# A change to a kernel

A Trainium2 kernel in Tile for eight cores. Each change is traced through the code before it is run; then its result is given, and at the end why.

## The inputs

From the reference program:

~~~python
kernel_name = 'mk_xattn_ffn_d2_seqx_r4_ba8db4'
~~~

The reference program's inputs, by name, type and shape, before any split over the cores:

~~~text
x: bfloat16 [4, 512, 512]
ctx_2048: bfloat16 [4, 512, 512]
mask_Bx1xS2_ff0: bfloat16 [4, 1, 512]
L0_ffn_Wsh_up: bfloat16 [2, 512, 256]
L0_ffn_Wsh_down: bfloat16 [2, 256, 512]
L0_ffn_Wrt_up: bfloat16 [16, 512, 256]
L0_ffn_Wrt_down: bfloat16 [16, 256, 512]
L0_ffn_W_router: bfloat16 [512, 16]
L1_xattn_Wq: bfloat16 [512, 2048]
L1_xattn_Wk: bfloat16 [512, 2048]
L1_xattn_Wv: bfloat16 [512, 2048]
L1_xattn_Wo: bfloat16 [2048, 512]
L1_ffn_W1: bfloat16 [2048, 512]
L1_ffn_W2: bfloat16 [512, 2048]
L1_ffn_W3: bfloat16 [2048, 512]
~~~

## The kernel

This version passes the check below.

~~~python
import functools
import numpy as np
import ml_dtypes
from concourse import bass, mybir
from concourse.libnrt import (
    TRN2_NUM_CORES_PER_NODE,
    PhysicalAddress,
    get_dma_mask_from_physical,
    logical_to_physical_core_id,
)
from concourse.kernels.custom_comms.operand import DstId, remote_transfer
F32 = mybir.dt.float32
I32 = mybir.dt.int32
BF = mybir.dt.bfloat16
AX = mybir.AxisListType
AL = mybir.AluOpType
AF = mybir.ActivationFunctionType
GROUPS = [list(range(8))]
NODE = TRN2_NUM_CORES_PER_NODE
PAIR_SPEC = ("core_a", "core_b")
ALL_SPEC = ("core_a", "core_b", "hbm")
def input_shard_spec():
    return {
        "x": (PAIR_SPEC, "hbm", None),
        "ctx_2048": (PAIR_SPEC, None, None),
        "mask_Bx1xS2_ff0": (PAIR_SPEC, None, None),
        "L1_xattn_Wk": (None, "hbm"),
        "L1_xattn_Wv": (None, "hbm"),
        "L1_ffn_W1": (ALL_SPEC, None),
        "L1_ffn_W2": (ALL_SPEC, None),
        "L1_ffn_W3": (ALL_SPEC, None),
    }
def _hadamard(n):
    h = np.array([[1.0]], dtype=np.float32)
    while h.shape[0] < n:
        h = np.block([[h, h], [h, -h]])
    return h
@functools.cache
def _same_arms():
    return [logical_to_physical_core_id(g, 0, trn_type="TRN2") for g in range(NODE)] == [
        logical_to_physical_core_id(g, 1, trn_type="TRN2") for g in range(NODE)
    ]
def _arm_target(arm, rank):
    lg = arm.logical % NODE
    tgt = lg - lg % 8 + rank
    phys = logical_to_physical_core_id(tgt, arm.node_id_4 & 1, trn_type="TRN2")
    mask = get_dma_mask_from_physical(arm.pa.phys, phys)
    pa = PhysicalAddress.from_phys(phys)
    return DstId(rid=pa.rid, pnc=pa.pnc), [e for e in range(16) if mask >> e & 1]
def kernel(tc, ins, outs):
    nc = tc.nc
    out = outs[0]
    n_arms = NODE if _same_arms() else 4 * NODE
    ident_d = nc.inline_tensor(np.eye(128, dtype=np.float32).astype(ml_dtypes.bfloat16), name="ident_b")
    had_d = nc.inline_tensor(_hadamard(128).astype(ml_dtypes.bfloat16), name="had128")
    sel = np.zeros((16, 16, 128), np.float32)
    for e in range(16):
        sel[e, e, :] = 1.0
    sel_d = nc.inline_tensor(sel.astype(ml_dtypes.bfloat16), name="sel16")
    from contextlib import ExitStack
    with ExitStack() as st:
        C = st.enter_context(tc.sbuf_pool(name="const", bufs=1))
        wk2 = st.enter_context(tc.sbuf_pool(name="work", bufs=2))
        wk4 = st.enter_context(tc.sbuf_pool(name="work4", bufs=4))
        OV = st.enter_context(tc.sbuf_pool(name="ov", bufs=1))
        turns = {}
        def ov(name, shape, dtype, off):
            return OV.tile(shape, dtype, name=name, tag="%s_%d" % (name, off), offset=off)
        def rot(name, shape, dtype, off, n, size):
            k = turns.get(name, 0)
            turns[name] = k + 1
            return OV.tile(shape, dtype, name=name, tag="%s_%d" % (name, k), offset=off + (k % n) * size)
        KB = 1024
        pmm = st.enter_context(tc.psum_pool(name="pmm", bufs=4))
        ptr = st.enter_context(tc.psum_pool(name="ptr", bufs=2))
        pac = st.enter_context(tc.psum_pool(name="pac", bufs=2))
        ET = mybir.EngineType
        st.enter_context(tc.manual_schedule(engines={ET.PE, ET.Pool, ET.SP}))
        early = ExitStack()
        early.enter_context(tc.manual_schedule(engines={ET.PE, ET.Pool, ET.SP, ET.Activation, ET.DVE}))
        x_bf = ov("x_bf", [128, 2, 512], BF, 90 * KB)
        nc.sync.dma_start(out=x_bf[:], in_=ins["x"][0].rearrange("(t p) f -> p t f", p=128))
        identb = C.tile([128, 128], BF, name="identb")
        nc.scalar.dma_start(out=identb[:], in_=ident_d[:])
        ctx = ov("ctx", [128, 4, 512], BF, 48 * KB)
        nc.sync.dma_start(out=ctx[:], in_=ins["ctx_2048"][0].rearrange("(t p) f -> p t f", p=128))
        wk_src = ins["L1_xattn_Wk"][:].rearrange("(c p) f -> p c f", p=128)
        wv_src = ins["L1_xattn_Wv"][:].rearrange("(c p) f -> p c f", p=128)
        Wk = [C.tile([128, 4, 512], BF, name="Wk%d" % i, tag="wkv%d" % i) for i in range(2)]
        Wv = [C.tile([128, 4, 512], BF, name="Wv%d" % i, tag="wkv%d" % (2 + i)) for i in range(2)]
        nc.sync.dma_start(out=Wk[0][:], in_=wk_src[:, :, 0:512])
        nc.sync.dma_start(out=Wk[1][:], in_=wk_src[:, :, 512:1024])
        nc.sync.dma_start(out=Wv[0][:], in_=wv_src[:, :, 0:512])
        nc.sync.dma_start(out=Wv[1][:], in_=wv_src[:, :, 512:1024])
        pid = nc.sync.partition_id()
        hb = nc.sync.snap(pid % 2)
        warm = C.tile([128, 512], BF, name="warm")
        nc.vector.memset(warm[:], 0.0)
        nhalf = C.tile([128, 1], F32, name="nhalf")
        nc.gpsimd.memset(nhalf[:], -0.5)
        ones2 = C.tile([2, 128], F32, name="ones2")
        nc.gpsimd.memset(ones2[:], 1.0)
        amall = C.tile([2, 8, 1], F32, name="amall")
        Kown = C.tile([128, 8, 512], BF, name="Kown")
        Vown = C.tile([128, 4, 1024], BF, name="Vown")
        Kpeer = C.tile([128, 8, 512], BF, name="Kpeer")
        Vpeer = C.tile([128, 4, 1024], BF, name="Vpeer")
        ccA = tc.collective(replica_groups=GROUPS, shared_outs=[amall[:], Kpeer[:], Vpeer[:]], sems=2)
        cc = ccA.__enter__()
        bias_b = ov("bias_b", [128, 512], BF, 114 * KB)
        nc.scalar.dma_start(out=bias_b[:], in_=ins["mask_Bx1xS2_ff0"][0, 0].partition_broadcast(128))
        def ln_a(xt):
            s6 = wk4.tile([128, 6], F32, name="s6")
            nc.vector.bn_stats(out=s6[:], in_=xt)
            mv = wk4.tile([128, 2], F32, name="mv")
            nc.vector.bn_aggr(out=mv[:], in_=s6[:])
            rs = wk4.tile([128, 1], F32, name="rs")
            ve = wk4.tile([128, 1], F32, name="ve")
            nc.vector.tensor_scalar(out=ve[:], in0=mv[:, 1:2], scalar1=1e-5, scalar2=None, op0=AL.add)
            nc.gpsimd.tensor_tensor(out=rs[:], in0=ve[:], in1=nhalf[:], op=AL.pow)
            return mv, rs
        def normed(xt, mr, dst):
            nc.vector.tensor_scalar(
                out=dst, in0=xt, scalar1=mr[0][:, 0:1], scalar2=mr[1][:], op0=AL.subtract, op1=AL.mult
            )
        def ln_pre(xt):
            mr = ln_a(xt)
            xn = wk2.tile([128, 512], BF, name="xn")
            normed(xt, mr, xn[:])
            return xn
        def transpose4(src, dst):
            pt = ptr.tile([128, 4, 128], BF, name="pt")
            for c in range(4):
                nc.tensor.transpose(pt[:, c, :], src[:, c * 128 : (c + 1) * 128], identb[:])
            nc.vector.tensor_copy(out=dst, in_=pt[:])
        def ln_post(xn, nm):
            xT = C.tile([128, 4, 128], BF, name="xT" + nm)
            transpose4(xn, xT[:])
            return xT
        pw_ = pac.tile([128, 512], F32, name="acc")
        for i in range(9):
            nc.tensor.matmul(pw_[:], lhsT=warm[:, 0:128], rhs=warm[:], start=True, stop=True)
        identf = C.tile([128, 128], F32, name="identf")
        nc.vector.tensor_copy(out=identf[:], in_=identb[:])
        y = ov("y", [128, 2, 512], F32, 60 * KB)
        am = C.tile([128, 2], F32, name="am")
        s6 = [wk4.tile([128, 6], F32, name="s6") for _ in range(2)]
        st_ = [
            (wk4.tile([128, 2], F32, name="mv"), wk4.tile([128, 1], F32, name="rs")) for _ in range(2)
        ]
        ve = [wk4.tile([128, 1], F32, name="ve") for _ in range(2)]
        for t in range(2):
            nc.vector.bn_stats(out=s6[t][:], in_=x_bf[:, t, :])
        for t in range(2):
            nc.vector.bn_aggr(out=st_[t][0][:], in_=s6[t][:])
        for t in range(2):
            nc.vector.tensor_scalar(out=ve[t][:], in0=st_[t][0][:, 1:2], scalar1=1e-5, scalar2=None, op0=AL.add)
            nc.gpsimd.tensor_tensor(out=st_[t][1][:], in0=ve[t][:], in1=nhalf[:], op=AL.pow)
        nc.vector.tensor_reduce(
            out=am[:, 1:2], in_=ctx[:], axis=AX.XY, op=AL.max, apply_absolute_value=True
        )
        for t in range(2):
            normed(x_bf[:, t, :], st_[t], y[:, t, :])
        nc.vector.tensor_reduce(out=am[:, 0:1], in_=y[:], axis=AX.XY, op=AL.max, apply_absolute_value=True)
        ctxT = ov("ctxT", [128, 4, 512], BF, 68 * KB)
        for c in range(4):
            pt = ptr.tile([128, 4, 128], BF, name="pt")
            for kt in range(4):
                nc.tensor.transpose(pt[:, kt, :], ctx[:, kt, c * 128 : (c + 1) * 128], identb[:])
            nc.scalar.copy(ctxT[:, c, :], pt[:].rearrange("p a b -> p (a b)"))
        def k_head(h):
            p = pmm.tile([128, 512], F32, name="mm")
            for c in range(4):
                nc.tensor.matmul(
                    p[:], lhsT=Wk[h // 4][:, c, (h % 4) * 128 : (h % 4 + 1) * 128], rhs=ctxT[:, c, :],
                    start=c == 0, stop=c == 3,
                )
            nc.scalar.copy(Kown[:, h, :], p[:])
        def v_part(i):
            hf, kt = i // 4, i % 4
            p = pmm.tile([128, 512], F32, name="mm")
            for c in range(4):
                nc.tensor.matmul(
                    p[:], lhsT=ctxT[:, c, kt * 128 : (kt + 1) * 128], rhs=Wv[hf][:, c, :],
                    start=c == 0, stop=c == 3,
                )
            nc.scalar.copy(Vown[:, kt, hf * 512 : (hf + 1) * 512], p[:])
        for h in range(3):
            k_head(h)
        pam = pac.tile([2, 128], F32, name="acc")
        nc.tensor.matmul(pam[:], lhsT=am[:], rhs=identf[:], start=True, stop=True)
        amloc = C.tile([2, 1], F32, name="amloc")
        nc.vector.tensor_reduce(out=amloc[:], in_=pam[:], axis=AX.X, op=AL.max)
        inc = cc.remote_dma_broadcast_einops(
            amall[:], amloc[:], remote_sem=cc.sems[0], repeat="R p f -> S p R f"
        )
        cc.wait_inc(cc.sems[0], inc, acquire=[amall[:]])
        xb = ov("xb", [128, 2, 512], F32, 64 * KB)
        for t in range(2):
            nc.gpsimd.tensor_tensor(out=xb[:, t, :], in0=x_bf[:, t, :], in1=bias_b[:], op=AL.add)
        k_head(3)
        gm = C.tile([2, 1], F32, name="gm")
        nc.vector.tensor_reduce(out=gm[:], in_=amall[:].rearrange("p a b -> p (a b)"), axis=AX.X, op=AL.max)
        gd = C.tile([2, 2], F32, name="gd")
        nc.vector.tensor_scalar(out=gd[:], in0=identf[0:2, 0:2], scalar1=gm[:, 0:1], scalar2=None, op0=AL.mult)
        pg = pac.tile([128, 2], F32, name="acc")
        nc.tensor.matmul(pg[:], lhsT=ones2[:], rhs=gd[:], start=True, stop=True)
        gb = C.tile([128, 2], F32, name="gb")
        nc.vector.tensor_scalar(out=gb[:], in0=pg[:], scalar1=1e-12, scalar2=None, op0=AL.max)
        rg = C.tile([128, 2], F32, name="rg")
        nc.vector.reciprocal(rg[:], gb[:])
        VK = float(2 ** 20 + 1)
        sv = C.tile([128, 2], F32, name="sv")
        nc.vector.tensor_scalar(out=sv[:], in0=rg[:], scalar1=448.0, scalar2=None, op0=AL.mult)
        inv = C.tile([128, 1], F32, name="inv")
        nc.vector.tensor_scalar(
            out=inv[:], in0=gb[:, 0:1], scalar1=gb[:, 1:2], scalar2=1.0 / (448.0 * 448.0), op0=AL.mult, op1=AL.mult
        )
        gate = ov("gate", [2, 18, 1024], BF, 0)
        nc.vector.tensor_copy(out=gate[:, :, 0], in_=amall[:, 0:1, 0].to_broadcast([2, 18]))
        wup, wdn = [], []
        def load_expert(i):
            u = rot("wu", [128, 4, 256], BF, 0, 8, 2 * KB)
            d = rot("wd", [128, 2, 512], BF, 16 * KB, 10, 2 * KB)
            srcu = ins["L0_ffn_Wsh_up"][i] if i < 2 else ins["L0_ffn_Wrt_up"][i - 2]
            srcd = ins["L0_ffn_Wsh_down"][i] if i < 2 else ins["L0_ffn_Wrt_down"][i - 2]
            nc.sync.dma_start(out=u[:], in_=srcu.rearrange("(c p) f -> p c f", p=128))
            nc.sync.dma_start(out=d[:], in_=srcd.rearrange("(c p) f -> p c f", p=128))
            wup.append(u)
            wdn.append(d)
        load_expert(0)
        Wr = C.tile([128, 4, 16], BF, name="Wr")
        nc.sync.dma_start(out=Wr[:], in_=ins["L0_ffn_W_router"][:].rearrange("(c p) f -> p c f", p=128))
        W13 = ov("W13", [128, 2, 2, 512], BF, 52 * KB)
        nc.sync.dma_start(out=W13[:, 0], in_=ins["L1_ffn_W1"][:].rearrange("(t p) f -> p t f", p=128))
        load_expert(1)
        nc.sync.dma_start(out=W13[:, 1], in_=ins["L1_ffn_W3"][:].rearrange("(t p) f -> p t f", p=128))
        W2 = ov("W2", [64, 2048], BF, 56 * KB)
        nc.sync.dma_start(out=W2[:], in_=ins["L1_ffn_W2"][:])
        had = C.tile([128, 128], BF, name="had")
        nc.sync.dma_start(out=had[:], in_=had_d[:])
        selt = C.tile([16, 16, 128], BF, name="selt")
        nc.sync.dma_start(out=selt[:], in_=sel_d[:])
        for i in range(2, 8):
            load_expert(i)
        Wq = C.tile([128, 2, 4, 1024], BF, name="Wq")
        wq_src = ins["L1_xattn_Wq"][:].rearrange("(c p) f -> p c f", p=128)
        for s, off in ((0, hb * 1024), (1, (1 - hb) * 1024)):
            nc.sync.dma_start(out=Wq[:, s], in_=wq_src[:, :, bass.ds(off, 1024)])
        ctxq = ov("ctxq", [128, 4, 512], BF, 72 * KB)
        xq = ov("xq", [128, 2, 512], BF, 92 * KB)
        M0 = float(1.5 * 2 ** 14)
        def q_scale(src, k):
            z = rot("qz", [128, 512], F32, 98 * KB, 3, 2 * KB)
            nc.scalar.activation(z[:], src, AF.Copy, scale=sv[:, k : k + 1])
            return z
        def q_pool(z):
            t1 = rot("qt", [128, 512], F32, 110 * KB, 2, 2 * KB)
            nc.scalar.mul(t1[:], z[:], VK)
            d = rot("qd", [128, 512], F32, 104 * KB, 3, 2 * KB)
            nc.gpsimd.tensor_tensor(out=d[:], in0=t1[:], in1=z[:], op=AL.subtract)
            nc.gpsimd.tensor_tensor(out=d[:], in0=t1[:], in1=d[:], op=AL.subtract)
            return d
        def q_dve(z):
            d = rot("qd", [128, 512], F32, 104 * KB, 3, 2 * KB)
            nc.vector.scalar_tensor_tensor(
                out=d[:], in0=z[:], scalar=VK, in1=z[:], op0=AL.mult, op1=AL.subtract
            )
            nc.vector.scalar_tensor_tensor(
                out=d[:], in0=z[:], scalar=VK, in1=d[:], op0=AL.mult, op1=AL.subtract
            )
            return d
        def q_fin(d, dst):
            nc.vector.tensor_scalar(out=dst, in0=d[:], scalar1=M0, scalar2=M0, op0=AL.add, op1=AL.subtract)
            nc.vector.tensor_scalar(out=dst, in0=dst, scalar1=448.0, scalar2=-448.0, op0=AL.min, op1=AL.max)
        xqT = ov("xqT", [128, 2, 4, 128], BF, 94 * KB)
        def q_round(z):
            return [
                lambda d: nc.vector.scalar_tensor_tensor(
                    out=d[:], in0=z[:], scalar=VK, in1=z[:], op0=AL.mult, op1=AL.subtract
                ),
                lambda d: nc.vector.scalar_tensor_tensor(
                    out=d[:], in0=z[:], scalar=VK, in1=d[:], op0=AL.mult, op1=AL.subtract
                ),
            ]
        def q_dve2(z0, z1, dst0, dst1):
            d = [rot("qd", [128, 512], F32, 104 * KB, 3, 2 * KB) for _ in range(2)]
            for k in range(2):
                for z_, d_ in ((z0, d[0]), (z1, d[1])):
                    q_round(z_)[k](d_)
            for d_, o in ((d[0], dst0), (d[1], dst1)):
                nc.vector.tensor_scalar(out=o, in0=d_[:], scalar1=M0, scalar2=M0, op0=AL.add, op1=AL.subtract)
            for o in (dst0, dst1):
                nc.vector.tensor_scalar(out=o, in0=o, scalar1=448.0, scalar2=-448.0, op0=AL.min, op1=AL.max)
        z3 = q_scale(ctx[:, 3, :], 1)
        zx = q_scale(y[:, 0, :], 0)
        d3 = q_pool(z3)
        k_head(4)
        z0 = q_scale(ctx[:, 0, :], 1)
        q_dve2(zx, z0, xq[:, 0, :], ctxq[:, 0, :])
        k_head(5)
        d2 = q_pool(q_scale(ctx[:, 2, :], 1))
        k_head(6)
        z1 = q_scale(ctx[:, 1, :], 1)
        k_head(7)
        v_part(0)
        v_part(1)
        q_fin(d3, ctxq[:, 3, :])
        transpose4(xq[:, 0, :], xqT[:, 0])
        zy = q_scale(y[:, 1, :], 0)
        q_dve2(z1, zy, ctxq[:, 1, :], xq[:, 1, :])
        v_part(2)
        v_part(3)
        q_fin(d2, ctxq[:, 2, :])
        v_part(4)
        x1 = C.tile([128, 2, 512], F32, name="x1")
        def l0_mm(t):
            p = pac.tile([128, 512], F32, name="acc")
            for n, c in enumerate((0, 3, 1, 2)):
                nc.tensor.matmul(p[:], lhsT=xqT[:, t, c, :], rhs=ctxq[:, c, :], start=n == 0, stop=n == 3)
            nc.vector.scalar_tensor_tensor(
                out=x1[:, t, :], in0=p[:], scalar=inv[:, 0:1], in1=xb[:, t, :], op0=AL.mult, op1=AL.add
            )
        xn0 = [None, None]
        l0_mm(0)
        mr = ln_a(x1[:, 0, :])
        transpose4(xq[:, 1, :], xqT[:, 1])
        xn0[0] = wk2.tile([128, 512], BF, name="xn")
        normed(x1[:, 0, :], mr, xn0[0][:])
        v_part(5)
        l0_mm(1)
        xn0[1] = ln_pre(x1[:, 1, :])
        v_part(6)
        v_part(7)
        for arm in tc.SwitchCoreId([mybir.EngineType.Pool], n=n_arms):
            dst, eng = _arm_target(arm, (arm.logical % 8) ^ 1)
            eng = eng[: len(eng) // 2 * 2]
            half = len(eng) // 2
            kv_inc = 2 * half
            tr = []
            for es, s_, d_ in ((eng[:half], Kown, Kpeer), (eng[half:], Vown, Vpeer)):
                tr.append(
                    remote_transfer(
                        dst_ids=[dst], dma_engine_mask=sum(1 << e for e in es),
                        remote_sem=cc.sems[1].sem,
                        src=s_[:].rearrange("p a b -> p (a b)"), dst=d_[:].rearrange("p a b -> p (a b)"),
                    )
                )
            cc.remote_dma_fused(tr)
        cc.wait_inc(cc.sems[1], kv_inc, acquire=[Kpeer[:], Vpeer[:]])
        ccA.__exit__(None, None, None)
        wsend = ov("wsend", [128, 3, 1024], BF, 84 * KB)
        def w13_T(w):
            pt = ptr.tile([128, 4, 2, 128], BF, name="pt")
            for c in range(4):
                for hh in range(2):
                    nc.tensor.transpose(pt[:, c, hh, :], W13[:, w, hh, c * 128 : (c + 1) * 128], identb[:])
            nc.scalar.copy(wsend[:, w, :], pt[:].rearrange("p a b c -> p (a b c)"))
        w2t = ov("w2t", [128, 1024], BF, 96 * KB)
        def w2_T():
            pt = ptr.tile([128, 16, 64], BF, name="pt")
            for a in range(16):
                nc.tensor.transpose(pt[:, a, :], W2[:, a * 128 : (a + 1) * 128], identb[0:64, 0:64])
            nc.scalar.copy(w2t[:], pt[:].rearrange("p a b -> p (a b)"))
        gT = C.tile([16, 256], BF, name="gT")
        gates = {}
        def router(t):
            pl = ptr.tile([128, 16], F32, name="pt")
            for c in range(4):
                nc.tensor.matmul(pl[:], lhsT=xT0[t][:, c, :], rhs=Wr[:, c, :], start=c == 0, stop=c == 3)
            lg = wk2.tile([128, 16], F32, name="lg")
            nc.vector.tensor_copy(out=lg[:], in_=pl[:])
            m8 = wk2.tile([128, 8], F32, name="m8")
            nc.vector.max(out=m8[:], in_=lg[:])
            nm = wk2.tile([128, 1], F32, name="nm")
            nc.vector.tensor_scalar(out=nm[:], in0=m8[:, 0:1], scalar1=-1.0, scalar2=None, op0=AL.mult)
            ex = wk2.tile([128, 16], F32, name="ex")
            sm = wk2.tile([128, 1], F32, name="sm")
            nc.scalar.activation(ex[:], lg[:], AF.Exp, bias=nm[:, 0:1], accum_out=sm[:])
            rsm = wk2.tile([128, 1], F32, name="rsm")
            nc.vector.reciprocal(rsm[:], sm[:])
            g1 = wk2.tile([128, 16], F32, name="g1")
            nc.vector.scalar_tensor_tensor(
                out=g1[:], in0=lg[:], scalar=m8[:, 1:2], in1=ex[:], op0=AL.is_ge, op1=AL.mult
            )
            g2 = wk2.tile([128, 16], BF, name="g2")
            nc.vector.tensor_scalar(out=g2[:], in0=g1[:], scalar1=rsm[:, 0:1], scalar2=None, op0=AL.mult)
            gates[t] = g2
        def gate_T(t):
            pgt = ptr.tile([16, 128], BF, name="pt")
            nc.tensor.transpose(pgt[:], gates[t][:], identb[:])
            nc.vector.tensor_copy(out=gT[:, t * 128 : (t + 1) * 128], in_=pgt[:])
        gbc = ov("gbc", [128, 16, 256], BF, 98 * KB)
        yacc = [pac.tile([128, 512], F32, name="acc") for _ in range(2)]
        mids, ups = {}, {}
        def up_part(i, t):
            if t == 0:
                ups[i] = pmm.tile([128, 2, 256], F32, name="mm")
            p = ups[i]
            for j in range(2):
                for c in range(4):
                    nc.tensor.matmul(
                        p[:, j, t * 128 : (t + 1) * 128], lhsT=wup[i][:, c, j * 128 : (j + 1) * 128],
                        rhs=xT0[t][:, c, :], start=c == 0, stop=c == 3,
                    )
            if t == 1 and i > 2:
                up_act(i)
        def up_act(i):
            if True:
                p = ups[i]
                m = rot("mid", [128, 2, 256], BF, 36 * KB, 6, KB)
                nc.scalar.activation(m[:], p[:], AF.Gelu)
                mids[i] = m
        def gate_bc(e):
            pgb = ptr.tile([128, 2, 256], F32, name="pt")
            for q in range(2):
                nc.tensor.matmul(pgb[:, q, :], lhsT=selt[:, e + q, :], rhs=gT[:], start=True, stop=True)
            nc.scalar.copy(gbc[:, e : e + 2, :], pgb[:])
        def gate_mul(i):
            mg = rot("midg", [128, 2, 256], BF, 64 * KB, 12, KB)
            for j in range(2):
                nc.vector.tensor_tensor(out=mg[:, j, :], in0=mids[i][:, j, :], in1=gbc[:, i - 2, :], op=AL.mult)
            mids[i] = mg
        def moe_down(i, t):
            for j in range(2):
                nc.tensor.matmul(
                    yacc[t][:], lhsT=mids[i][:, j, t * 128 : (t + 1) * 128], rhs=wdn[i][:, j, :],
                    start=(i == 0 and j == 0), stop=(i == 17 and j == 1),
                )
        LAG, HOLD = 3, 8
        xT0 = [ln_post(xn0[0], "b0"), None]
        router(0)
        up_part(0, 0)
        up_part(1, 0)
        up_part(2, 0)
        xT0[1] = ln_post(xn0[1], "b1")
        router(1)
        up_part(0, 1)
        up_part(1, 1)
        up_part(2, 1)
        for i in range(3):
            up_act(i)
        early.close()
        fw = [ov("fw%d" % i, [128, 16, 64], F32, (76 + 4 * i) * KB) for i in range(2)]
        def fwht_w2():
            for hf in range(2):
                p = ptr.tile([128, 512], F32, name="pt")
                nc.tensor.matmul(p[:], lhsT=had[:], rhs=w2t[:, hf * 512 : (hf + 1) * 512], start=True, stop=True)
                nc.scalar.mul(
                    fw[0][:, hf * 8 : (hf + 1) * 8, :].rearrange("p a b -> p (a b)"), p[:],
                    float(1.0 / np.sqrt(2048.0)),
                )
            cur = 0
            for s in range(4):
                h = 1 << s
                src = fw[cur][:].rearrange("p (g two h) d -> p g two (h d)", two=2, h=h)
                if s < 3:
                    dst = fw[1 - cur][:].rearrange("p (g two h) d -> p g two (h d)", two=2, h=h)
                else:
                    dst = wsend[:, 2, :].rearrange("p (g two hd) -> p g two hd", two=2, hd=h * 64)
                nc.gpsimd.tensor_tensor(out=dst[:, :, 0, :], in0=src[:, :, 0, :], in1=src[:, :, 1, :], op=AL.add)
                nc.gpsimd.tensor_tensor(
                    out=dst[:, :, 1, :], in0=src[:, :, 0, :], in1=src[:, :, 1, :], op=AL.subtract
                )
                cur = 1 - cur
        CUTS = ((0, 4), (4, 6), (6, 8))
        fin = [C.tile([128, 8, 256], BF, name="fin%d" % i, tag="wkv%d" % i) for i in range(3)]
        fin34 = C.tile([128, 2, 8, 128], BF, name="fin34", tag="wkv3")
        fin = [f[:] for f in fin] + [fin34[:, 0], fin34[:, 1]]
        junk = C.tile([128, 2], F32, name="junk")
        Wo = ov("Wo", [128, 2, 8, 512], BF, 48 * KB)
        wo_src = ins["L1_xattn_Wo"][:]
        for i in range(2, 18 + LAG):
            if i < 18:
                if i == 3:
                    gate_T(0)
                    gate_T(1)
                if i % 2 == 1:
                    gate_bc(i - 3)
                if i > 2:
                    up_part(i, 0)
                    up_part(i, 1)
                if i == 17:
                    nc.scalar.activation(junk[:, 0:1], mids[17][:, 0, 0:1], AF.Exp)
            if i == 3:
                w2_T()
            if i == 4:
                fwht_w2()
            if i in (6, 7):
                w13_T(i - 6)
            if 3 <= i <= 18:
                gate_mul(i - 1)
            if i >= LAG:
                moe_down(i - LAG, 0)
                if i - LAG < HOLD:
                    moe_down(i - LAG, 1)
            if i >= LAG and i - LAG + 8 < 18:
                load_expert(i - LAG + 8)
            if i == 12:
                for s, off in ((0, hb * 1024), (1, (1 - hb) * 1024)):
                    nc.sync.dma_start(
                        out=Wo[:, s], in_=wo_src[bass.ds(off, 1024), :].rearrange("(c p) f -> p c f", p=128)
                    )
        x2 = C.tile([128, 2, 512], F32, name="x2")
        nc.vector.tensor_tensor(out=x2[:, 0, :], in0=yacc[0][:], in1=x1[:, 0, :], op=AL.add)
        xn1 = [ln_pre(x2[:, 0, :])]
        for i in range(HOLD, HOLD + 6):
            moe_down(i, 1)
        xT1 = [ln_post(xn1[0], "c0"), None]
        for i in range(HOLD + 6, 18):
            moe_down(i, 1)
        nc.vector.tensor_tensor(out=x2[:, 1, :], in0=yacc[1][:], in1=x1[:, 1, :], op=AL.add)
        xn1.append(ln_pre(x2[:, 1, :]))
        wall = ov("wall", [128, 8, 3, 1024], BF, 0 * KB)
        ccB = tc.collective(
            replica_groups=GROUPS, shared_outs=[wall[:]] + fin, sems=5
        )
        cc = ccB.__enter__()
        inc = cc.remote_dma_broadcast_einops(
            wall[:].rearrange("p r w f -> p r (w f)"), wsend[:].rearrange("p w f -> p (w f)"),
            remote_sem=cc.sems[0], repeat="R p f -> S p R f",
        )
        cc.wait_inc(cc.sems[0], inc, acquire=[wall[:]])
        x3 = ov("x3", [128, 2, 512], F32, 88 * KB)
        qT = ov("qT", [128, 2, 16, 128], BF, 64 * KB)
        oT = ov("oT", [128, 2, 16, 128], BF, 72 * KB)
        SC = float(1.0 / np.sqrt(128.0))
        qp = {}
        def q_head(t, h):
            if h % 4 == 0:
                qp[t] = pmm.tile([128, 4, 128], F32, name="mm")
            p = qp[t]
            for c in range(4):
                nc.tensor.matmul(
                    p[:, h % 4, :], lhsT=Wq[:, h // 8, c, (h % 8) * 128 : (h % 8 + 1) * 128],
                    rhs=xT1[t][:, c, :], start=c == 0, stop=c == 3,
                )
            if h % 4 == 3:
                nc.scalar.mul(qT[:, t, h - 3 : h + 1, :], p[:], SC)
        pns, pTs, pos = {}, {}, {}
        def scores(t, h):
            Kt = (Kown if h < 8 else Kpeer)[:, h % 8, :]
            p = pmm.tile([128, 512], F32, name="mm")
            nc.tensor.matmul(p[:], lhsT=qT[:, t, h, :], rhs=Kt, start=True, stop=True)
            nmx = wk4.tile([128, 1], F32, name="nmx")
            nc.vector.tensor_reduce(out=nmx[:], in_=p[:], axis=AX.X, op=AL.max, negate=True)
            pe = rot("pe", [128, 512], BF, 94 * KB, 4, KB)
            ssum = wk4.tile([128, 1], F32, name="ssum")
            nc.scalar.activation(pe[:], p[:], AF.Exp, bias=nmx[:, 0:1], accum_out=ssum[:])
            rsu = wk4.tile([128, 1], F32, name="rsu")
            nc.vector.reciprocal(rsu[:], ssum[:])
            pn = rot("pn", [128, 512], BF, 98 * KB, 6, KB)
            nc.gpsimd.tensor_scalar(
                out=pn[:], in0=pe[:], scalar1=rsu[:, 0:1], scalar2=1.0, op0=AL.mult, op1=AL.mult
            )
            pns[t, h] = pn
        def probs_T(t, j):
            ptt = ptr.tile([128, 2, 4, 128], BF, name="pt")
            for k in range(2):
                for c in range(4):
                    nc.tensor.transpose(ptt[:, k, c, :], pns[t, 2 * j + k][:, c * 128 : (c + 1) * 128], identb[:])
            pT = rot("pT", [128, 2, 4, 128], BF, 104 * KB, 3, 2 * KB)
            nc.vector.tensor_copy(out=pT[:], in_=ptt[:])
            pTs[t, j] = pT
        def av(t, j):
            if j % 2 == 0:
                pos[t] = pac.tile([128, 4, 128], F32, name="acc")
            po = pos[t]
            for k in range(2):
                h = 2 * j + k
                Vt = Vown if h < 8 else Vpeer
                for c in range(4):
                    nc.tensor.matmul(
                        po[:, h % 4, :], lhsT=Vt[:, c, (h % 8) * 128 : (h % 8 + 1) * 128],
                        rhs=pTs[t, j][:, k, c, :], start=c == 0, stop=c == 3,
                    )
            if j % 2 == 1:
                g = j // 2
                nc.scalar.copy(oT[:, t, g * 4 : (g + 1) * 4, :], po[:])
        pw = {}
        def wo(t, hs):
            for h in hs:
                if h == 0:
                    pw[t] = pmm.tile([128, 512], F32, name="mm")
                nc.tensor.matmul(
                    pw[t][:], lhsT=oT[:, t, h, :], rhs=Wo[:, h // 8, h % 8, :], start=h == 0, stop=h == 15
                )
        def attn_out(t):
            nc.vector.tensor_tensor(out=x3[:, t, :], in0=pw[t][:], in1=x2[:, t, :], op=AL.add)
            return ln_pre(x3[:, t, :])
        steps = [(t, j) for t in range(2) for j in range(8)]
        fill = {i: [] for i in range(16)}
        q1 = list(range(16))
        for i, n in zip(range(2, 11), (2, 2, 2, 2, 2, 2, 2, 1, 1)):
            for _ in range(n):
                fill[i].append(functools.partial(q_head, 1, q1.pop(0)))
        for i, hs in ((11, (0, 3)), (12, (3, 6)), (13, (6, 9)), (14, (9, 12)), (15, (12, 16))):
            fill[i].append(functools.partial(wo, 0, range(*hs)))
        xn2 = [None, None]
        def score_pair(i):
            t, j = steps[i]
            scores(t, 2 * j)
            scores(t, 2 * j + 1)
        for g in range(4):
            for h in range(4 * g, 4 * g + 4):
                q_head(0, h)
            if 1 <= g < 3:
                score_pair(g - 1)
        xT1[1] = ln_post(xn1[1], "c1")
        for i in range(2, 16 + 2):
            if i < 16:
                score_pair(i)
                for f in fill[i]:
                    f()
                if i == 15:
                    xn2[0] = attn_out(0)
            probs_T(*steps[i - 2])
            if i >= 3:
                av(*steps[i - 3])
        nc.scalar.activation(junk[:, 1:2], pns[1, 15][:, 0:1], AF.Silu)
        wo(1, range(0, 12))
        av(*steps[15])
        xT2 = [ln_post(xn2[0], "d0"), None]
        fin_src = ov("fin_src", [128, 2, 512], BF, 92 * KB)
        hid = [ov("hid%d" % t, [128, 16, 128], BF, (80 + 4 * t) * KB) for t in range(2)]
        def ffn_up(t, g):
            pg_ = pmm.tile([128, 4, 128], F32, name="mm")
            pl_ = pmm.tile([128, 4, 128], F32, name="mm")
            for w, p in ((0, pg_), (1, pl_)):
                for k in range(4):
                    hc = g * 4 + k
                    for c in range(4):
                        lo = c * 256 + (hc % 2) * 128
                        nc.tensor.matmul(
                            p[:, k, :], lhsT=wall[:, hc // 2, w, lo : lo + 128], rhs=xT2[t][:, c, :],
                            start=c == 0, stop=c == 3,
                        )
            sg = rot("sg", [128, 4, 128], BF, 110 * KB, 4, KB)
            nc.scalar.activation(sg[:], pg_[:], AF.Silu)
            nc.vector.tensor_tensor(out=hid[t][:, g * 4 : (g + 1) * 4, :], in0=sg[:], in1=pl_[:], op=AL.mult)
        def ffn_down(t, r0, nr, ks, pd):
            for a in ks:
                nc.tensor.matmul(
                    pd[:].rearrange("p (r d) -> p r d", r=nr), lhsT=hid[t][:, a, :],
                    rhs=wall[:, r0 : r0 + nr, 2, a * 64 : (a + 1) * 64], start=a == 0, stop=a == 15,
                )
        dsts = out[:].rearrange("b (s t p) f -> t p (b s) f", t=2, p=128)
        def send(t, lo, n, dst_tiles, sem):
            k = len(dst_tiles)
            w = n // k
            def engines(src, dst_phys):
                m = get_dma_mask_from_physical(src, dst_phys)
                es = [e for e in range(16) if m >> e & 1]
                return es[: min(len(es), 8) // k * k]
            for arm in tc.SwitchCoreId([mybir.EngineType.Pool, mybir.EngineType.SP], n=n_arms):
                r = arm.logical % 8
                lg_ = arm.logical % NODE
                phys = [
                    logical_to_physical_core_id(lg_ - lg_ % 8 + q, arm.node_id_4 & 1, trn_type="TRN2")
                    for q in range(8)
                ]
                if r:
                    pa = PhysicalAddress.from_phys(phys[0])
                    es = engines(arm.pa.phys, phys[0])
                    per = len(es) // k
                    cc.remote_dma_fused(
                        [
                            remote_transfer(
                                dst_ids=[DstId(rid=pa.rid, pnc=pa.pnc)],
                                dma_engine_mask=sum(1 << e for e in es[q * per : (q + 1) * per]),
                                remote_sem=sem.sem, src=fin_src[:, t, lo + q * w : lo + (q + 1) * w],
                                dst=f[:, r, 0:w],
                            )
                            for q, f in enumerate(dst_tiles)
                        ]
                    )
                else:
                    nc.sync.dma_start(
                        out=dsts[t][:, 0, lo : lo + n], in_=fin_src[:, t, lo : lo + n]
                    )
                    total = sum(len(engines(phys[q], phys[0])) for q in range(1, 8))
                    cc.wait_inc(sem, total, acquire=list(dst_tiles))
                    for q, f in enumerate(dst_tiles):
                        nc.sync.dma_start(
                            out=dsts[t][:, 1:8, lo + q * w : lo + (q + 1) * w], in_=f[:, 1:8, 0:w]
                        )
        ffn_up(0, 0)
        wo(1, range(12, 16))
        xn2[1] = attn_out(1)
        ffn_up(0, 1)
        ffn_up(0, 2)
        xT2[1] = ln_post(xn2[1], "d1")
        ffn_up(0, 3)
        ffn_up(1, 0)
        pd = pac.tile([128, 512], F32, name="acc")
        ffn_down(0, 0, 8, range(16), pd)
        nc.vector.tensor_tensor(out=fin_src[:, 0, :], in0=pd[:], in1=x3[:, 0, :], op=AL.add)
        send(0, 0, 512, fin[0:2], cc.sems[1])
        for g in range(1, 4):
            ffn_up(1, g)
        for q, (r0, r1) in enumerate(CUTS):
            pd = pac.tile([128, (r1 - r0) * 64], F32, name="acc")
            ffn_down(1, r0, r1 - r0, range(16), pd)
            sl = slice(r0 * 64, r1 * 64)
            nc.vector.tensor_tensor(out=fin_src[:, 1, sl], in0=pd[:], in1=x3[:, 1, sl], op=AL.add)
            send(1, r0 * 64, (r1 - r0) * 64, fin[2 + q : 3 + q], cc.sems[2 + q])
        ccB.__exit__(None, None, None)
~~~

## The check

Each version is built for the chip and then run in the instruction-level simulator with its race detector on. The run must end, and the outputs must be finite and agree with the reference within bounds. A version can fail by a data race, a semaphore race, a deadlock, NaN or inf, wrong values, a read of memory that it has not written, or a refusal by the build. The simulator fills memory that was never written with NaN and refuses most reads of bytes that still belong to an earlier tile. Tile gives a tile its slot at its first write; tiles of one tag take their slots in the order in which the code first writes them, while other ready work may be reordered; a deadlock over slots is found when the kernel is built. The race detector takes semaphore waits and drains, with what follows from them, as order. Queue order serves between TensorE's matmuls and transposes, except in the row-tile case below; on another engine it does not order a compute instruction's write after an earlier compute instruction's read, whatever the distance. It also counts as data races, when nothing orders them, two engines on one PSUM bank and 32-partition quadrant, reads included; two matmuls from different row tiles of one tiling mode into one bank and quadrant; and two Pool instructions in which different Q7 cores both read or both write the same 16 partitions, the cores being counted from each operand's start partition. A wait on an engine's compute instruction covers its earlier compute instructions. Most reads of SBUF or PSUM bytes last written under another tensor's name are refused, padding included.

## Change 1, to the kernel above

~~~diff
--- before.py
+++ after.py
@@ -251,104 +251,83 @@
         xq = ov("xq", [128, 2, 512], BF, 92 * KB)
         M0 = float(1.5 * 2 ** 14)
         def q_scale(src, k):
-            z = rot("qz", [128, 512], F32, 98 * KB, 3, 2 * KB)
+            z = rot("qz", [128, 512], F32, 98 * KB, 6, 2 * KB)
             nc.scalar.activation(z[:], src, AF.Copy, scale=sv[:, k : k + 1])
             return z
         def q_pool(z):
             t1 = rot("qt", [128, 512], F32, 110 * KB, 2, 2 * KB)
             nc.scalar.mul(t1[:], z[:], VK)
-            d = rot("qd", [128, 512], F32, 104 * KB, 3, 2 * KB)
+            d = rot("qd", [128, 512], F32, 76 * KB, 6, 2 * KB)
             nc.gpsimd.tensor_tensor(out=d[:], in0=t1[:], in1=z[:], op=AL.subtract)
             nc.gpsimd.tensor_tensor(out=d[:], in0=t1[:], in1=d[:], op=AL.subtract)
             return d
-        def q_dve(z):
-            d = rot("qd", [128, 512], F32, 104 * KB, 3, 2 * KB)
+        def q_a(z):
+            d = rot("qd", [128, 512], F32, 76 * KB, 6, 2 * KB)
             nc.vector.scalar_tensor_tensor(
                 out=d[:], in0=z[:], scalar=VK, in1=z[:], op0=AL.mult, op1=AL.subtract
             )
+            return d
+        def q_b(z, d):
             nc.vector.scalar_tensor_tensor(
                 out=d[:], in0=z[:], scalar=VK, in1=d[:], op0=AL.mult, op1=AL.subtract
             )
-            return d
-        def q_fin(d, dst):
+        def q_c(d, dst):
             nc.vector.tensor_scalar(out=dst, in0=d[:], scalar1=M0, scalar2=M0, op0=AL.add, op1=AL.subtract)
+        def q_d(dst):
             nc.vector.tensor_scalar(out=dst, in0=dst, scalar1=448.0, scalar2=-448.0, op0=AL.min, op1=AL.max)
         xqT = ov("xqT", [128, 2, 4, 128], BF, 94 * KB)
-        def q_round(z):
-            return [
-                lambda d: nc.vector.scalar_tensor_tensor(
-                    out=d[:], in0=z[:], scalar=VK, in1=z[:], op0=AL.mult, op1=AL.subtract
-                ),
-                lambda d: nc.vector.scalar_tensor_tensor(
-                    out=d[:], in0=z[:], scalar=VK, in1=d[:], op0=AL.mult, op1=AL.subtract
-                ),
-            ]
-        def q_dve2(z0, z1, dst0, dst1):
-            d = [rot("qd", [128, 512], F32, 104 * KB, 3, 2 * KB) for _ in range(2)]
-            for k in range(2):
-                for z_, d_ in ((z0, d[0]), (z1, d[1])):
-                    q_round(z_)[k](d_)
-            for d_, o in ((d[0], dst0), (d[1], dst1)):
-                nc.vector.tensor_scalar(out=o, in0=d_[:], scalar1=M0, scalar2=M0, op0=AL.add, op1=AL.subtract)
-            for o in (dst0, dst1):
-                nc.vector.tensor_scalar(out=o, in0=o, scalar1=448.0, scalar2=-448.0, op0=AL.min, op1=AL.max)
-        z3 = q_scale(ctx[:, 3, :], 1)
-        zx = q_scale(y[:, 0, :], 0)
-        d3 = q_pool(z3)
-        k_head(4)
-        z0 = q_scale(ctx[:, 0, :], 1)
-        q_dve2(zx, z0, xq[:, 0, :], ctxq[:, 0, :])
-        k_head(5)
-        d2 = q_pool(q_scale(ctx[:, 2, :], 1))
-        k_head(6)
-        z1 = q_scale(ctx[:, 1, :], 1)
-        k_head(7)
-        v_part(0)
-        v_part(1)
-        q_fin(d3, ctxq[:, 3, :])
-        transpose4(xq[:, 0, :], xqT[:, 0])
-        zy = q_scale(y[:, 1, :], 0)
-        q_dve2(z1, zy, ctxq[:, 1, :], xq[:, 1, :])
-        v_part(2)
-        v_part(3)
-        q_fin(d2, ctxq[:, 2, :])
-        v_part(4)
         x1 = C.tile([128, 2, 512], F32, name="x1")
         def l0_mm(t):
             p = pac.tile([128, 512], F32, name="acc")
-            for n, c in enumerate((0, 3, 1, 2)):
+            for n, c in enumerate((0, 3, 2, 1)):
                 nc.tensor.matmul(p[:], lhsT=xqT[:, t, c, :], rhs=ctxq[:, c, :], start=n == 0, stop=n == 3)
             nc.vector.scalar_tensor_tensor(
                 out=x1[:, t, :], in0=p[:], scalar=inv[:, 0:1], in1=xb[:, t, :], op0=AL.mult, op1=AL.add
             )
-        xn0 = [None, None]
+        zx = q_scale(y[:, 0, :], 0)
+        dx = q_a(zx)
+        z3 = q_scale(ctx[:, 3, :], 1)
+        d3 = q_pool(z3)
+        q_b(zx, dx)
+        z0 = q_scale(ctx[:, 0, :], 1)
+        k_head(4)
+        q_c(dx, xq[:, 0, :])
+        d0 = q_a(z0)
+        q_d(xq[:, 0, :])
+        q_b(z0, d0)
+        z2 = q_scale(ctx[:, 2, :], 1)
+        d2 = q_pool(z2)
+        k_head(5)
+        z1 = q_scale(ctx[:, 1, :], 1)
+        k_head(6)
+        transpose4(xq[:, 0, :], xqT[:, 0])
+        q_c(d0, ctxq[:, 0, :])
+        d1 = q_a(z1)
+        q_d(ctxq[:, 0, :])
+        q_c(d3, ctxq[:, 3, :])
+        q_b(z1, d1)
+        zy = q_scale(y[:, 1, :], 0)
+        dy = q_pool(zy)
+        k_head(7)
+        v_part(0)
+        q_d(ctxq[:, 3, :])
+        q_c(d1, ctxq[:, 1, :])
+        q_c(d2, ctxq[:, 2, :])
+        q_d(ctxq[:, 1, :])
+        q_d(ctxq[:, 2, :])
+        v_part(1)
+        v_part(2)
+        v_part(3)
         l0_mm(0)
-        mr = ln_a(x1[:, 0, :])
+        q_c(dy, xq[:, 1, :])
+        v_part(4)
+        q_d(xq[:, 1, :])
         transpose4(xq[:, 1, :], xqT[:, 1])
-        xn0[0] = wk2.tile([128, 512], BF, name="xn")
-        normed(x1[:, 0, :], mr, xn0[0][:])
+        xn0 = [ln_pre(x1[:, 0, :]), None]
         v_part(5)
         l0_mm(1)
+        xT0 = [ln_post(xn0[0], "b0"), None]
         xn0[1] = ln_pre(x1[:, 1, :])
-        v_part(6)
-        v_part(7)
-        for arm in tc.SwitchCoreId([mybir.EngineType.Pool], n=n_arms):
-            dst, eng = _arm_target(arm, (arm.logical % 8) ^ 1)
-            eng = eng[: len(eng) // 2 * 2]
-            half = len(eng) // 2
-            kv_inc = 2 * half
-            tr = []
-            for es, s_, d_ in ((eng[:half], Kown, Kpeer), (eng[half:], Vown, Vpeer)):
-                tr.append(
-                    remote_transfer(
-                        dst_ids=[dst], dma_engine_mask=sum(1 << e for e in es),
-                        remote_sem=cc.sems[1].sem,
-                        src=s_[:].rearrange("p a b -> p (a b)"), dst=d_[:].rearrange("p a b -> p (a b)"),
-                    )
-                )
-            cc.remote_dma_fused(tr)
-        cc.wait_inc(cc.sems[1], kv_inc, acquire=[Kpeer[:], Vpeer[:]])
-        ccA.__exit__(None, None, None)
         wsend = ov("wsend", [128, 3, 1024], BF, 84 * KB)
         def w13_T(w):
             pt = ptr.tile([128, 4, 2, 128], BF, name="pt")
@@ -417,7 +396,8 @@
                 nc.tensor.matmul(pgb[:, q, :], lhsT=selt[:, e + q, :], rhs=gT[:], start=True, stop=True)
             nc.scalar.copy(gbc[:, e : e + 2, :], pgb[:])
         def gate_mul(i):
-            mg = rot("midg", [128, 2, 256], BF, 64 * KB, 12, KB)
+            k = (i - 2) % 12
+            mg = ov("midg%d" % i, [128, 2, 256], BF, (42 + k if k < 4 else 60 + k) * KB)
             for j in range(2):
                 nc.vector.tensor_tensor(out=mg[:, j, :], in0=mids[i][:, j, :], in1=gbc[:, i - 2, :], op=AL.mult)
             mids[i] = mg
@@ -427,11 +407,12 @@
                     yacc[t][:], lhsT=mids[i][:, j, t * 128 : (t + 1) * 128], rhs=wdn[i][:, j, :],
                     start=(i == 0 and j == 0), stop=(i == 17 and j == 1),
                 )
-        LAG, HOLD = 3, 8
-        xT0 = [ln_post(xn0[0], "b0"), None]
+        LAG, HOLD = 4, 8
+        v_part(6)
         router(0)
         up_part(0, 0)
         up_part(1, 0)
+        v_part(7)
         up_part(2, 0)
         xT0[1] = ln_post(xn0[1], "b1")
         router(1)
@@ -440,6 +421,23 @@
         up_part(2, 1)
         for i in range(3):
             up_act(i)
+        for arm in tc.SwitchCoreId([mybir.EngineType.Pool], n=n_arms):
+            dst, eng = _arm_target(arm, (arm.logical % 8) ^ 1)
+            eng = eng[: len(eng) // 2 * 2]
+            half = len(eng) // 2
+            kv_inc = 2 * half
+            tr = []
+            for es, s_, d_ in ((eng[:half], Kown, Kpeer), (eng[half:], Vown, Vpeer)):
+                tr.append(
+                    remote_transfer(
+                        dst_ids=[dst], dma_engine_mask=sum(1 << e for e in es),
+                        remote_sem=cc.sems[1].sem,
+                        src=s_[:].rearrange("p a b -> p (a b)"), dst=d_[:].rearrange("p a b -> p (a b)"),
+                    )
+                )
+            cc.remote_dma_fused(tr)
+        cc.wait_inc(cc.sems[1], kv_inc, acquire=[Kpeer[:], Vpeer[:]])
+        ccA.__exit__(None, None, None)
         early.close()
         fw = [ov("fw%d" % i, [128, 16, 64], F32, (76 + 4 * i) * KB) for i in range(2)]
         def fwht_w2():
@@ -463,33 +461,31 @@
                     out=dst[:, :, 1, :], in0=src[:, :, 0, :], in1=src[:, :, 1, :], op=AL.subtract
                 )
                 cur = 1 - cur
-        CUTS = ((0, 4), (4, 6), (6, 8))
-        fin = [C.tile([128, 8, 256], BF, name="fin%d" % i, tag="wkv%d" % i) for i in range(3)]
-        fin34 = C.tile([128, 2, 8, 128], BF, name="fin34", tag="wkv3")
-        fin = [f[:] for f in fin] + [fin34[:, 0], fin34[:, 1]]
+        CUTS = ((0, 4), (4, 8))
+        fin = [C.tile([128, 8, 256], BF, name="fin%d" % i, tag="wkv%d" % i)[:] for i in range(4)]
         junk = C.tile([128, 2], F32, name="junk")
         Wo = ov("Wo", [128, 2, 8, 512], BF, 48 * KB)
         wo_src = ins["L1_xattn_Wo"][:]
         for i in range(2, 18 + LAG):
             if i < 18:
-                if i == 3:
-                    gate_T(0)
-                    gate_T(1)
-                if i % 2 == 1:
-                    gate_bc(i - 3)
                 if i > 2:
                     up_part(i, 0)
                     up_part(i, 1)
                 if i == 17:
                     nc.scalar.activation(junk[:, 0:1], mids[17][:, 0, 0:1], AF.Exp)
             if i == 3:
+                gate_T(0)
+                gate_T(1)
+            if i == 4:
                 w2_T()
-            if i == 4:
+            if i == 5:
                 fwht_w2()
-            if i in (6, 7):
-                w13_T(i - 6)
-            if 3 <= i <= 18:
-                gate_mul(i - 1)
+            if i in (8, 10):
+                w13_T(i // 2 - 4)
+            if i >= 4 and i % 2 == 0 and i < 20:
+                gate_bc(i - 4)
+            if 4 <= i <= 19:
+                gate_mul(i - 2)
             if i >= LAG:
                 moe_down(i - LAG, 0)
                 if i - LAG < HOLD:
@@ -507,20 +503,6 @@
         for i in range(HOLD, HOLD + 6):
             moe_down(i, 1)
         xT1 = [ln_post(xn1[0], "c0"), None]
-        for i in range(HOLD + 6, 18):
-            moe_down(i, 1)
-        nc.vector.tensor_tensor(out=x2[:, 1, :], in0=yacc[1][:], in1=x1[:, 1, :], op=AL.add)
-        xn1.append(ln_pre(x2[:, 1, :]))
-        wall = ov("wall", [128, 8, 3, 1024], BF, 0 * KB)
-        ccB = tc.collective(
-            replica_groups=GROUPS, shared_outs=[wall[:]] + fin, sems=5
-        )
-        cc = ccB.__enter__()
-        inc = cc.remote_dma_broadcast_einops(
-            wall[:].rearrange("p r w f -> p r (w f)"), wsend[:].rearrange("p w f -> p (w f)"),
-            remote_sem=cc.sems[0], repeat="R p f -> S p R f",
-        )
-        cc.wait_inc(cc.sems[0], inc, acquire=[wall[:]])
         x3 = ov("x3", [128, 2, 512], F32, 88 * KB)
         qT = ov("qT", [128, 2, 16, 128], BF, 64 * KB)
         oT = ov("oT", [128, 2, 16, 128], BF, 72 * KB)
@@ -591,23 +573,44 @@
         steps = [(t, j) for t in range(2) for j in range(8)]
         fill = {i: [] for i in range(16)}
         q1 = list(range(16))
-        for i, n in zip(range(2, 11), (2, 2, 2, 2, 2, 2, 2, 1, 1)):
+        for i, n in zip(range(4, 12), (2, 2, 2, 2, 2, 2, 2, 2)):
             for _ in range(n):
                 fill[i].append(functools.partial(q_head, 1, q1.pop(0)))
-        for i, hs in ((11, (0, 3)), (12, (3, 6)), (13, (6, 9)), (14, (9, 12)), (15, (12, 16))):
+        for i, hs in ((12, (0, 4)), (13, (4, 8)), (14, (8, 12)), (15, (12, 16))):
             fill[i].append(functools.partial(wo, 0, range(*hs)))
         xn2 = [None, None]
         def score_pair(i):
             t, j = steps[i]
             scores(t, 2 * j)
             scores(t, 2 * j + 1)
-        for g in range(4):
+        def q_group(g):
             for h in range(4 * g, 4 * g + 4):
                 q_head(0, h)
-            if 1 <= g < 3:
-                score_pair(g - 1)
-        xT1[1] = ln_post(xn1[1], "c1")
+        moe_down(14, 1)
+        q_group(0)
+        q_group(1)
+        moe_down(15, 1)
+        score_pair(0)
+        q_group(2)
+        moe_down(16, 1)
+        score_pair(1)
+        moe_down(17, 1)
+        nc.vector.tensor_tensor(out=x2[:, 1, :], in0=yacc[1][:], in1=x1[:, 1, :], op=AL.add)
+        xn1.append(ln_pre(x2[:, 1, :]))
+        q_group(3)
+        wall = ov("wall", [128, 8, 3, 1024], BF, 0 * KB)
+        ccB = tc.collective(
+            replica_groups=GROUPS, shared_outs=[wall[:]] + fin, sems=4
+        )
+        cc = ccB.__enter__()
+        inc = cc.remote_dma_broadcast_einops(
+            wall[:].rearrange("p r w f -> p r (w f)"), wsend[:].rearrange("p w f -> p (w f)"),
+            remote_sem=cc.sems[0], repeat="R p f -> S p R f",
+        )
+        cc.wait_inc(cc.sems[0], inc, acquire=[wall[:]])
         for i in range(2, 16 + 2):
+            if i == 4:
+                xT1[1] = ln_post(xn1[1], "c1")
             if i < 16:
                 score_pair(i)
                 for f in fill[i]:
~~~

### Trace

1. The hunks in order.
   - `qz` goes to 6 slots at 98 KB, and `qd` moves to 76 KB with 6 slots. The quantising helpers split into `q_a..q_d`, `l0_mm` takes chunks 0,3,2,1, and the early sequence is reordered. `zy` goes to Pool.
   - The K/V exchange moves below `up_act`.
   - `midg` gets fixed offsets, `LAG` becomes 4, and `v_part(6)` and `v_part(7)` interleave with `up_part`.
   - `CUTS` has two parts, and `fin` is four tiles on `wkv0..3`.
   - The expert loop shifts `gate_T`, `w2_T`, `fwht_w2`, `w13_T`, `gate_bc` and `gate_mul`.
   - Held `moe_down(14..17, 1)` mix with `q_group` and the first score pairs. `ccB` opens later with `sems=4`. `fill` and `xT1[1]` move.

2. Early offsets. Creation order for `qz` is zx, z3, z0, z2, z1, zy, so 98, 100, ..., 108 KB, ending at 110 where `qt` starts. For `qd` it is dx 76, d3 78, d0 80, d2 82, d1 84, dy 86, ending at 88. Neighbours are `ctxq` at 72–76 and `x_bf` at 90–92. No early tile sits in 76–88. `qt` has three uses on two slots: the third, for zy, waits for Pool's last read of d3's `t1`. Pool's d3 needs only earlier ACT work, so no cycle arises.

3. Is every value made before use? ctxq 0 takes q_a, q_b, q_c, q_d from z0. ctxq 3 takes Pool's d3, q_c, q_d. Chunks 1 and 2 have both q_c and q_d before `l0_mm(0)`. `xq[:, 0, :]` is finished before its `transpose4`. `xq[:, 1, :]` gets q_c(dy), q_d, and its transpose before `l0_mm(1)`. The `(0, 3, 2, 1)` sum has one start and one stop. All eight `k_head` and all eight `v_part` calls remain, once each. `dy` uses the same Pool formula, with fp32 SBUF operands, as d3 and d2.

4. Can the fixed early order hang? `l0_mm(0)` waits for q_d of ctxq 2, whose DVE predecessors need Pool's d3 and d2 and ACT's z1. ACT's `zy` needs `y`, made far earlier. `xT0[0]` transposes need `xn0[0]`, whose DVE work precedes that copy and whose `pow` follows dy on Pool. Every wait points backward in emission. This closes.

5. PSUM `mm`, four slots: v6, ups0, ups1, v7, then ups2. The fifth needs a bank freed by v6's `nc.scalar.copy`. That copy precedes the up activations in ACT's fixed order and depends only on earlier matmuls. The next user, ups3, comes after `up_act(0..2)`. No slot cycle.

6. Exchange. `Kown` and `Vown` are complete, since `v_part(7)` precedes the `remote_dma_fused(tr)` call. The `cc.wait_inc(cc.sems[1], kv_inc, acquire=[Kpeer[:], Vpeer[:]])` line moves with it, and `ccA.__exit__` follows. First use of `Kpeer` is head 8, in `score_pair(4)`, much later. `cc` is still ccA's object there, because ccB rebinds it only afterwards.

7. Expert loop. At i=3 `gate_T` fills `gT`. At i=4 `gate_bc(0)` writes gbc 0 and 1 and `gate_mul(2)` reads 0; at i=5 `gate_mul(3)` reads 1. At i=18 `gate_bc(14)` writes 14 and 15, read by `gate_mul(16)` and, at i=19, `gate_mul(17)`. Both calls lie outside `if i < 18`, so they do run. `moe_down(i - 4)` at i=21 reads expert 17. Each gated expert is multiplied two trips before.

8. Does a held tile get overwritten? `mid` slot 0 is reused by expert 6 at i=6, and ungated expert 0 is consumed at i=4; slot 1 likewise at i=5 before i=7. `midg` k is (i-2) mod 12: experts 2..5 sit at 42..45 KB, 6..13 at 64..71, 14..17 at 42..45 again. Expert 14 is written at i=16, and expert 2 was read for both halves at i=6; 17 replaces 5, done at i=9. Experts 8..17, held for half 1, occupy ten different places. `mid` ends at 42 and `Wo` begins at 48, so 42–46 is clear.

9. Weights. At i=4 expert 8 loads, at i=13 expert 17. wd 10 reuses slot 0 at i=6, after `moe_down(0)` at i=4. wd 17 reuses slot 7 at i=13, after expert 7 at i=11, both halves since 7 is below HOLD. wu 17 reuses wu 9, used at i=9. `Wo` at i=12 covers W13 (52–56), last read by `w13_T(1)` at i=10, and W2, read at i=4. SP's wait on that does not block anything PE needs earlier.

10. `fw` (76–84) and `wsend` (84–90) now overlie old `qd` bytes; every `qd` reader is issued before `early.close()`, so the releases precede. `gbc` over `qz` is the same case.

11. `qT` at 64–72 is now written before `moe_down(14..17, 1)`. Could it overwrite a live midg? Experts 6..13 own 64–72, and both halves of them are issued before `q_group(0)`. Experts 14..17 sit at 42–46, outside `qT`. The move of `midg` below 48 closes this. `pn`, at 98–104, follows the last gbc reader. `wall` (0–48) covers midg 14..17 and wd, and opens only after `moe_down(17, 1)`. `yacc[1]` is read out before `av` wants an `acc` bank at i=3.

12. Second-half queries. `fill[4..11]` holds 16 heads. Scores (1, 0) at i=8 need qT groups closed at i=5; i=10 needs i=7; i=12 needs i=9; i=14 needs i=11. `xT1[1]` is made at i=4 before that fill. `wo` blocks 12..15 cover heads 0..15; the last oT group of half 0 is copied after `av` at i=10. One q or wo bank plus two score banks fit four.

13. Output. `fin` has four 4 KiB tiles, the same size as the `wkv` weights, finished by `v_part(7)`. The cuts use `fin[2]`, `fin[3]` with sems 2 and 3; `sems=4` covers indices 0..3. With n=256, w=256 equals the tile width, and `r=4` matches 256 columns.

14. Forecast: no fault stands. The riskiest new access is the early `qT` write beside unfinished held experts, closed by `(42 + k if k < 4 else 60 + k) * KB`. A pass is expected, with residual doubt over the reshuffled slot order around ccB.

Verdict before the run: it passes the check (chance of passing: 85 in 100).

### Result

The version passed the check.

## Why change 1 passed

A near version deadlocked:

~~~text
concourse.bass_interp.DeadlockException: Deadlock detected!
Tile qT_1663 (needed by I-1684, InstActivation from kernel.py::520) is waiting for a slot of tag 'qT_65536' of pool 'ov' (bufs=1); live tiles on the bytes of that tag's free slots: midg_1617, midg_1622.
If tiles on the same bytes must be live at the same time, give one of them other bytes, for example with offset= or a larger ring window.
Core 0, ins I-1706, InstMatmult from kernel.py::525 deadlocked waiting for instruction I-1684, InstActivation from kernel.py::520 to complete in instruction I-1706
[cut]
~~~

From that version to this one:

~~~diff
--- before.py
+++ after.py
@@ -397,5 +397,6 @@
             nc.scalar.copy(gbc[:, e : e + 2, :], pgb[:])
         def gate_mul(i):
-            mg = rot("midg", [128, 2, 256], BF, 64 * KB, 12, KB)
+            k = (i - 2) % 12
+            mg = ov("midg%d" % i, [128, 2, 256], BF, (42 + k if k < 4 else 60 + k) * KB)
             for j in range(2):
                 nc.vector.tensor_tensor(out=mg[:, j, :], in0=mids[i][:, j, :], in1=gbc[:, i - 2, :], op=AL.mult)
~~~

The place most easily broken is the early write of `qT`. Its bytes are 64 to 72 KB, and `q_group(0)` triggers its first write before `moe_down(15, 1)`, `moe_down(16, 1)` and `moe_down(17, 1)` are issued. Those calls still read gated tiles.

The rule, from the message: a tile cannot take a slot while live tiles hold its bytes. From the code, PE runs in the written order under `manual_schedule`.

In the near version, `rot("midg", ..., 64 * KB, 12, KB)` put experts 14 to 17 back at 64 to 67 KB. The message says `qT_1663`, needed by the activation I-1684, waits on `midg_1617` and `midg_1622`, while matmul I-1706 waits for I-1684. I-1706 is likely the first matmul of `score_pair(0)`: experts 14 and 15 have been consumed by then, and the two live tiles are likely 16 and 17. Their last readers stand behind it on PE, so the cycle closes. Tile found it while building.

The passing lines place residues 0 to 3 at `42 + k`, so experts 14 to 17 lie at 42 to 46 KB, between `mid` (36 to 42) and `Wo` (from 48). Experts 6 to 13, which lay at 68 to 76 KB in the near version, take 64 to 72 KB, and every `moe_down` on them is issued before `q_group(0)`. So `qT` waits only for earlier work.

On a chip. No chip run of this version is shown, and a pass in the simulator leaves that open.

The trace in hindsight. The forecast was right. Step 11 decided it: it asked whether `qT` meets live gated tiles and closed the question with the split at 42 KB, and step 14 named the same access as riskiest. Step 8 supplied the placement, which recounts: expert 14 takes 42 KB at i=16, after expert 2 was last read at i=6, and expert 17 takes 45 KB after expert 5 at i=9. One detail of step 11 is false: it has `qT` written before `moe_down(14..17, 1)`, but `moe_down(14, 1)` is issued before `q_group(0)`, so only the calls for 15 to 17 come after the first write of `qT`. The step's conclusion does not depend on it. The pass settles the doubt left in step 14 over slot order around `ccB`.

To carry over. When a later phase's tile is first written before the last reads of held tiles in a fixed PE order, work out the held tiles' final ring offsets after wrap-around and check that none lies on the new tile's bytes.
